# A change to a kernel

A Trainium2 kernel in Tile for eight cores. Each change is traced through the code before it is run; then its result is given, and at the end why.

## The inputs

The reference program's inputs, by name, type and shape, before any split over the cores:

~~~text
x: bfloat16 [32, 512, 64]
adj: bfloat16 [512, 512]
L0_gnn_weight_self: bfloat16 [64, 64]
L0_gnn_weight_neighbor: bfloat16 [64, 64]
L0_gnn_bias: bfloat16 [64]
L1_gnn_net_params: bfloat16 [8192]
L2_gnn_W: bfloat16 [64, 64]
L2_gnn_a: bfloat16 [128]
L3_gnn_Wh: bfloat16 [8, 64, 128]
L3_gnn_bh: bfloat16 [8, 128]
L3_gnn_W_out: bfloat16 [1024, 64]
L3_gnn_b_out: bfloat16 [64]
~~~

## The kernel

This version passes the check below.

~~~python
from concourse import mybir, bass
from concourse.masks import make_identity
F32 = mybir.dt.float32
BF = mybir.dt.bfloat16
F16 = mybir.dt.float16
AF = mybir.ActivationFunctionType
ALU = mybir.AluOpType
AX = mybir.AxisListType
P = 128
T = 4
N = 512
F = 64
H = 8
D = 128
NB = 4
BIG2 = -9000000000000000.0
BIG3 = -1e16
def input_shard_spec():
    return {"x": (("core_a", "core_b", "hbm"), None, None)}
def kernel(tc, ins, outs):
    nc = tc.nc
    V, S, G, PE = nc.vector, nc.scalar, nc.gpsimd, nc.tensor
    out = outs[0]
    with (
        tc.sbuf_pool(name="const", bufs=1) as cp,
        tc.sbuf_pool(name="state", bufs=1) as sp,
        tc.sbuf_pool(name="work", bufs=2) as wp,
        tc.sbuf_pool(name="small", bufs=4) as mp,
        tc.psum_pool(name="ps_s", bufs=4) as ps_s,
        tc.psum_pool(name="ps_a", bufs=2) as ps_a,
        tc.psum_pool(name="ps_o", bufs=1) as ps_o,
        tc.psum_pool(name="ps_h", bufs=1) as ps_h,
    ):
        S.preload_act_table_set("natural_log_exp_and_others")
        xin = cp.tile([P, NB, T, F], BF, name="xin")
        nc.sync.dma_start(out=xin[:], in_=ins["x"][:, :, :].rearrange("b (p t) f -> p b t f", t=T))
        adjn = wp.tile([P, T, N], BF, name="pts", bufs=4)
        nc.sync.dma_start(out=adjn[:], in_=ins["adj"][:, :].rearrange("(p t) m -> p t m", t=T))
        idf = cp.tile([P, P], F32, name="idf")
        make_identity(nc, idf[:])
        idb = cp.tile([P, P], BF, name="idb")
        G.tensor_copy(idb[:], idf[:])
        idh = cp.tile([P, P], F16, name="idh")
        G.tensor_copy(idh[:], idf[:])
        bWs = cp.tile([P, 2, F], BF, name="bWs")
        bWn = cp.tile([P, 2, F], BF, name="bWn")
        bW1 = cp.tile([P, 2, 2, F], BF, name="bW1")
        V.memset(bWs[:], 0.0)
        V.memset(bWn[:], 0.0)
        V.memset(bW1[:], 0.0)
        npv = ins["L1_gnn_net_params"][:].rearrange("(l f g) -> f l g", l=2, f=F)
        WhP = cp.tile([P, H // 2, D], BF, name="WhP")
        WhZ = cp.tile([P, H // 2, 2, D], BF, name="WhZ")
        G.memset(WhZ[:], 0.0)
        wv = ins["L3_gnn_Wh"][:, :, :].rearrange("(i two) c d -> two c i d", two=2)
        b0 = cp.tile([P, 2, F], BF, name="b0")
        V.memset(b0[:], 0.0)
        b0v = ins["L0_gnn_bias"][:].rearrange("(o f) -> o f", o=1)
        for h in range(2):
            sl = slice(h * F, (h + 1) * F)
            nc.sync.dma_start(out=bWs[sl, h, :], in_=ins["L0_gnn_weight_self"][:, :])
            nc.sync.dma_start(out=bWn[sl, h, :], in_=ins["L0_gnn_weight_neighbor"][:, :])
            nc.sync.dma_start(out=b0[0:1, h, :], in_=b0v)
        for h in range(2):
            nc.sync.dma_start(out=bW1[h * F:(h + 1) * F, :, h, :], in_=npv)
        W2d = cp.tile([F, 2, F], BF, name="W2d")
        for h in range(2):
            nc.sync.dma_start(out=W2d[:, h, :], in_=ins["L2_gnn_W"][:, :])
        a2 = cp.tile([F, 2], BF, name="a2")
        with nc.allow_non_contiguous_dma("small"):
            nc.sync.dma_start(out=a2[:], in_=ins["L2_gnn_a"][:].rearrange("(k f) -> f k", k=2))
        for h in range(2):
            nc.sync.dma_start(out=WhP[h * F:(h + 1) * F, :, :], in_=wv[h])
            nc.sync.dma_start(out=WhZ[h * F:(h + 1) * F, :, h, :], in_=wv[h])
        bhn = cp.tile([H, D], BF, name="bhn")
        nc.sync.dma_start(out=bhn[:], in_=ins["L3_gnn_bh"][:, :])
        Wout = cp.tile([P, H, F], BF, name="Wout")
        nc.sync.dma_start(out=Wout[:], in_=ins["L3_gnn_W_out"][:, :].rearrange("(h d) f -> d h f", h=H))
        bout = cp.tile([P, F], BF, name="bout")
        nc.sync.dma_start(out=bout[:], in_=ins["L3_gnn_b_out"][:].rearrange("(o f) -> o f", o=1).to_broadcast([P, F]))
        dum = cp.tile([P, 2 * P], BF, name="dum")
        V.memset(dum[:], 0.0)
        ones = cp.tile([P, P], BF, name="ones")
        V.memset(ones[:], 0.0)
        V.memset(ones[0:1, :], 1.0)
        eps = cp.tile([P, 1], F32, name="eps")
        V.memset(eps[:], 1e-5)
        adjv = adjn[:].rearrange("p t (q j) -> p t j q", j=T)
        adjT = cp.tile([P, T, N], BF, name="adjT")
        def transpose_adj():
            for j in range(T):
                pt = ps_s.tile([P, 2 * N], BF, name="pq")
                for t in range(T):
                    PE.transpose(pt[:, t * P:(t + 1) * P], adjv[:, t, j, :], idb[:])
                S.copy(adjT[:, j, :], pt[:, 0:N])
            for t in range(T):
                G.tensor_copy(adjp[:, t, :].rearrange("p (j q) -> p j q", j=T), adjv[:, t])
        adjp = cp.tile([P, T, N], BF, name="adjp")
        mask3 = wp.tile([P, T, N], F16, name="p", bufs=3)
        mask3b = cp.tile([P, T, N], BF, name="mask3b")
        adjm = cp.tile([P, T, N], BF, name="adjm")
        mb2 = cp.tile([P, T, N], BF, name="mb2")
        nid = cp.tile([P, P], BF, name="nid")
        W2T = cp.tile([P, 2, F], BF, name="W2T")
        wa1 = cp.tile([P, 2, N], F16, name="wa1")
        wa2 = cp.tile([P, 2, P], F16, name="wa2")
        bhT = cp.tile([P, H], F32, name="bhT")
        crow = cp.tile([P, T, F], BF, name="crow")
        M = cp.tile([P, H // 2, F], BF, name="M")
        A = cp.tile([P, H // 2, P], BF, name="A")
        G.memset(A[:], 0.0)
        G.memset(W2T[:], 0.0)
        G.memset(wa1[:], 0.0)
        G.memset(wa2[:], 0.0)
        rhs = [[cp.tile([P, 8, N], F16, name="rhs%d%d" % (k, e)) for e in range(2)] for k in range(2)]
        Z = [[cp.tile([P, N], BF, name="z%d%d" % (k, e)) for e in range(2)] for k in range(2)]
        def warm(n):
            ph = ps_h.tile([P, T, F], F32, name="ph")
            for _ in range(n):
                PE.matmul(ph[:].rearrange("p t f -> p (t f)"), dum[:, 0:P], dum[:], start=True, stop=True)
        def masks():
            V.tensor_scalar(mask3[:], adjp[:], 0.0, None, ALU.is_equal)
            V.tensor_scalar(nid[:], idf[:], BIG3, None, ALU.mult)
            for k in range(2):
                for e in range(2):
                    dst = slice(F, P) if e == 0 else slice(0, F)
                    rv = rhs[k][e][dst, :, :].rearrange("p (t o) n -> p t o n", o=2)
                    for o in range(2):
                        nc.sync.dma_start(out=rv[:, :, o, :], in_=mask3[o * F:(o + 1) * F, :, :])
                    lo = F if e == 0 else 0
                    G.tensor_copy(Z[k][e][dst, :].rearrange("p (k n) -> p k n", n=F),
                                  nid[dst, lo:lo + F].unsqueeze(1).to_broadcast([F, 8, F]))
            V.tensor_scalar(mb2[:], adjp[:], 0.0, BIG2, ALU.is_le, ALU.mult)
            V.tensor_scalar(mask3b[:], adjp[:], 0.0, None, ALU.is_equal)
        def setup_l2():
            pt = ps_s.tile([P, 2 * N], BF, name="pq")
            PE.transpose(pt[:, 0:F], W2d[:].rearrange("o k f -> o (k f)"), idb[0:F, 0:F])
            S.copy(W2T[0:F, 0, :], pt[0:F, 0:F])
            S.copy(W2T[F:P, 1, :], pt[F:P, 0:F])
            pa = ps_s.tile([P, N], F32, name="pq")
            PE.matmul(pa[:, 0:2], W2d[:].rearrange("o k f -> o (k f)"), a2[:], start=True, stop=True)
            wac = mp.tile([P, 2], F32, name="wac", bufs=1)
            S.copy(wac[:], pa[:, 0:2])
            for b in range(2):
                sl = slice(b * F, (b + 1) * F)
                G.tensor_copy(wa2[sl, b, :], wac[sl, 1:2].to_broadcast([F, P]))
                G.tensor_copy(wa1[sl, b, :], wac[sl, 0:1].to_broadcast([F, N]))
        bhb = cp.tile([P, H], BF, name="bhb")
        wt = cp.tile([P, N], BF, name="wt")
        def setup_l3():
            V.tensor_tensor(adjm[:], adjp[:], mask3b[:], ALU.add)
            pt = ps_a.tile([P, 2 * N], BF, name="pa")
            PE.transpose(pt[:, 0:H], bhn[:], idb[0:H, 0:H])
            S.copy(bhb[:], pt[:, 0:H])
            S.activation(bhT[:], pt[:, 0:H], AF.Copy, scale=0.99)
            yield
            pt = ps_a.tile([P, 2 * N], BF, name="pa")
            for i in range(H // 2):
                PE.transpose(pt[:, i * P:(i + 1) * P], WhP[:, i, :], idb[:])
            S.copy(wt[:], pt[:, 0:N])
            yield
            pa = ps_a.tile([P, N], F32, name="pa")
            for h in range(H):
                PE.matmul(pa[0:1, 0:F], bhb[:, h:h + 1], Wout[:, h, :], start=(h == 0), stop=(h == H - 1))
            G.memset(crow[:], 0.0)
            S.activation(crow[0:1], pa[0:1, 0:F].unsqueeze(1).to_broadcast([1, T, F]), AF.Copy, scale=0.01)
            yield
            pa = ps_a.tile([P, N], F32, name="pa")
            for h in range(H):
                w = wt[:, h * F:(h + 1) * F]
                PE.matmul(pa[0:F, h * F:(h + 1) * F], w, w, start=True, stop=True)
            S.copy(A[0:F].rearrange("c i d -> c (i d)"), pa[0:F, :])
            yield
            pa = ps_a.tile([P, N], F32, name="pa")
            for h in range(H):
                PE.matmul(pa[(h % 2) * F:(h % 2 + 1) * F, (h // 2) * F:(h // 2 + 1) * F], wt[:, h * F:(h + 1) * F],
                          Wout[:, h, :], start=True, stop=True)
            S.activation(M[:].rearrange("p i f -> p (i f)"), pa[:, 0:H // 2 * F], AF.Copy, scale=0.01)
            yield
        def ln_stats(xv, nb):
            st = mp.tile([P, nb * T, 6], F32, name="ln_s")
            mv = mp.tile([P, nb, T, 2], F32, name="ln_m")
            for b in range(nb):
                for t in range(T):
                    V.bn_stats(st[:, b * T + t, :], xv[:, b, t, :])
            for b in range(nb):
                for t in range(T):
                    V.bn_aggr(mv[:, b, t, :], st[:, b * T + t, :])
            return mv
        def ln_rstd(mv, nb):
            lv = mp.tile([P, nb, T], F32, name="ln_l")
            S.activation(lv[:], mv[:, :, :, 1], AF.Ln, bias=eps[:])
            r = mp.tile([P, nb, T], F32, name="ln_r")
            S.activation(r[:], lv[:], AF.Exp, scale=-0.5)
            return r
        def ln_center(xv, mv, E):
            c = wp.tile([P, T, F], F32, name="ln_c")
            E.tensor_tensor(c[:], xv, mv[:, :, 0:1].to_broadcast([P, T, F]), ALU.subtract)
            return c
        def ln_apply(c, r, hv):
            V.scalar_tensor_tensor(hv, c[:], 0.0, r.unsqueeze(2).to_broadcast([P, T, F]), ALU.max, ALU.mult)
        def layernorm(xv, hv):
            mv = ln_stats(xv, 2)
            c = [ln_center(xv[:, b], mv[:, b], (V, G)[b]) for b in range(2)]
            r = ln_rstd(mv, 2)
            for b in range(2):
                ln_apply(c[b], r[:, b], hv[:, :, b, :])
        def transpose_pair(src, dst, idn, dt):
            pt = ps_a.tile([P, 2 * N], dt, name="pa")
            for t in range(T):
                PE.transpose(pt[:, t * P:(t + 1) * P], src[:, t, :], idn[:])
            S.copy(dst[:], pt[:, 0:N])
        def normalise(u, dst):
            V.tensor_tensor(dst, u.po[:, :, 0:F], u.r[:].unsqueeze(2).to_broadcast([P, T, F]), ALU.mult)
        def adj_mul(h):
            pa = ps_a.tile([P, N], F32, name="pa")
            for j in range(T):
                PE.matmul(pa[:], h[:, j, :], adjT[:, j, :], start=(j == 0), stop=(j == T - 1))
            return pa
        xs = [[sp.tile([P, 2, T, F], F32, name="x%d_%d" % (i, k)) for i in (1, 2, 3)] for k in range(2)]
        st = {}
        def flat(v):
            return v.rearrange("p b f -> p (b f)")
        def prologue(k):
            xv = xin[:, 2 * k:2 * k + 2]
            x1, x2, x3 = xs[k]
            h = wp.tile([P, T, 2, F], F16, name="h")
            layernorm(xv, h)
            yield
            pa = adj_mul(h[:].rearrange("p t b f -> p t (b f)"))
            ts = wp.tile([P, N], F16, name="ts")
            S.copy(ts[:], pa[:])
            hT = wp.tile([P, N], F16, name="hT")
            transpose_pair(h[:].rearrange("p t b f -> p t (b f)"), hT, idh, F16)
            po = ps_s.tile([P, T, 2, F], F32, name="pq")
            for t in range(T):
                o, tl = flat(po[:, t]), slice(t * P, (t + 1) * P)
                PE.matmul(o, ones[:], flat(b0[:]), start=True, stop=False)
                PE.matmul(o, ts[:, tl], flat(bWn[:]), start=False, stop=False)
                PE.matmul(o, hT[:, tl], flat(bWs[:]), start=False, stop=True)
            yield
            V.tensor_tensor(x1[:], xv, po[:].rearrange("p t b f -> p b t f"), ALU.add)
            h = wp.tile([P, T, 2, F], F16, name="h")
            layernorm(x1, h)
            yield
            pa = adj_mul(h[:].rearrange("p t b f -> p t (b f)"))
            ts = wp.tile([P, N], F16, name="ts")
            S.copy(ts[:], pa[:])
            po = ps_s.tile([P, T, 2, F], F32, name="pq")
            for t in range(T):
                PE.matmul(flat(po[:, t]), ts[:, t * P:(t + 1) * P], flat(bW1[:, 0]), start=True, stop=True)
            z = wp.tile([P, T, P], BF, name="z")
            S.activation(z[:], po[:].rearrange("p t b f -> p t (b f)"), AF.Relu)
            yield
            pa = adj_mul(z)
            tz = wp.tile([P, N], BF, name="tz")
            S.copy(tz[:], pa[:])
            po = ps_s.tile([P, T, 2, F], F32, name="pq")
            for t in range(T):
                PE.matmul(flat(po[:, t]), tz[:, t * P:(t + 1) * P], flat(bW1[:, 1]), start=True, stop=True)
            yield
            for b in range(2):
                V.scalar_tensor_tensor(x2[:, b], po[:, :, b, :], 0.0, x1[:, b], ALU.max, ALU.add)
            h = wp.tile([P, T, 2, F], F16, name="h")
            layernorm(x2, h)
            yield
            hT = wp.tile([P, N], F16, name="hT2")
            transpose_pair(h[:].rearrange("p t b f -> p t (b f)"), hT, idh, F16)
            po = ps_s.tile([P, T, 2, F], F32, name="pq")
            for t in range(T):
                PE.matmul(flat(po[:, t]), hT[:, t * P:(t + 1) * P], flat(W2T[:]), start=True, stop=True)
            wh = wp.tile([P, 2, T, F + 1], F16, name="wh")
            G.memset(wh[:, :, :, F:F + 1], 1.0)
            S.copy(wh[:, :, :, 0:F].rearrange("p b t f -> p t b f"), po[:])
            st[k] = (hT, wh)
            yield
        tasks = {}
        def add(slot, fn, prio=3):
            tasks.setdefault(slot, []).append((prio, fn))
        taken = set()
        used = set()
        def free(g):
            while g in used:
                g += 1
            used.add(g)
            return g
        def window(g):
            while taken & {g, g + 1, g + 2}:
                g += 1
            taken.update((g, g + 1, g + 2))
            return g
        def add_back(u, g, rv, done, short=False):
            g = window(g)
            def av(ts):
                if 0 in ts:
                    u.po = ps_o.tile([P, T, F + 1], F32, name="po")
                for t in ts:
                    for j in range(T):
                        PE.matmul(u.po[:, t, :], u.pts[:, t * T + j, :], rv()[:, j, :], start=(j == 0), stop=(j == T - 1))
            def rec():
                u.r = mp.tile([P, T], F32, name="rec")
                V.reciprocal(u.r[:], u.po[:, :, F])
            if short:
                add(g, lambda: av(range(T)), 0)
                add(g + 1, rec, 0)
                add(g + 1, done, 2)
                return g
            add(g, lambda: av((0, 1)), 0)
            add(g + 1, lambda: av((2, 3)), 0)
            add(g + 2, rec, 0)
            add(g + 3, done, -1)
            return g
        def add_transpose(u, g, dma, lag=8, last=False):
            if dma:
                def go():
                    u.pts = wp.tile([P, T * T, P], F16, name="pts", bufs=4)
                    nc.sync.dma_start_transpose(out=u.pts[:], in_=u.p[:].rearrange("p t m -> p (t m)"))
                add(g, go, 2)
                return g + lag
            def half(v):
                if v == 0:
                    u.pts = wp.tile([P, T * T, P], F16, name="pts", bufs=4)
                pt = ps_s.tile([P, 2 * N], F16, name="pq")
                for c in range(8):
                    t, j = 2 * v + c // T, c % T
                    PE.transpose(pt[:, c * P:(c + 1) * P], u.p[:, t, j * P:(j + 1) * P], idh[:])
                u.pt = pt
                if last:
                    evac(v)
            def evac(v):
                pt = u.pt
                dv = u.pts[:, 8 * v:8 * v + 8, :].rearrange("p c n -> p (c n)")
                if v and last:
                    S.copy(dv[:, 0:N], pt[:, 0:N])
                    V.tensor_copy(dv[:, N:], pt[:, N:])
                elif v:
                    S.copy(dv, pt[:])
                else:
                    V.tensor_copy(dv, pt[:])
            if last:
                add(g, lambda: half(0))
                add(g + 2, lambda: half(1))
                return g + 3
            for v in range(2):
                add(g + 2 * v, lambda v=v: half(v))
                add(g + 2 * v, lambda v=v: evac(v))
            return g + 3
        class Obj:
            pass
        def soft(u, t):
            if t == 0:
                u.p = wp.tile([P, T, N], F16, name="p", bufs=3)
            pq = u.pq[t]
            sc = wp.tile([P, N], F32, name="lg", bufs=6)
            mx = mp.tile([P, 1], F32, name="mx", bufs=8)
            V.tensor_tensor_reduce(sc[:], pq[:], adjm[:, t, :], 1.0, -3.0e38, ALU.mult, ALU.max, mx[:])
            nm = mp.tile([P, 1], F32, name="nm", bufs=8)
            G.tensor_scalar(nm[:], mx[:], -1.0, None, ALU.mult)
            S.activation(u.p[:, t, :], sc[:], AF.Exp, bias=nm[:])
        LEAD = 2
        def l2_unit(b, g, dma):
            u = Obj()
            x2, x3 = xs[b // 2][1][:, b % 2], xs[b // 2][2][:, b % 2]
            def scores(t):
                hT = st[b // 2][0]
                if t == 0:
                    u.pq, u.p2 = {}, {}
                    u.lg = [wp.tile([P, N], F32, name="lg", bufs=6) for t in range(T)]
                    u.mx = mp.tile([P, T], F32, name="mx2")
                pq = u.pq[t] = ps_s.tile([P, N], F32, name="pq")
                PE.matmul(pq[:], hT[:, t * P:(t + 1) * P], wa1[:, b % 2, :], start=True, stop=False)
                PE.matmul(pq[:], wa2[:, b % 2, :], hT[:], start=False, stop=True)
            def top(t):
                V.tensor_tensor_reduce(u.lg[t][:], u.pq[t][:], mb2[:, t, :], 1.0, -3.0e38, ALU.add, ALU.max, u.mx[:, t:t + 1])
            def leaky(t):
                if t % 2:
                    V.scalar_tensor_tensor(u.lg[t][:], u.lg[t][:], 0.2, u.lg[t][:], ALU.mult, ALU.max)
            def mid():
                m2 = mp.tile([P, T], F32, name="m2")
                V.scalar_tensor_tensor(m2[:], u.mx[:], 0.2, u.mx[:], ALU.mult, ALU.max)
                u.nm = mp.tile([P, T], F32, name="m1")
                V.tensor_scalar(u.nm[:], m2[:], -1.0, None, ALU.mult)
                u.p = wp.tile([P, T, N], F16, name="p", bufs=3)
            def ex(t):
                S.activation(u.p[:, t, :], u.lg[t][:], AF.Exp, bias=u.nm[:, t:t + 1])
                if t % 2 == 0:
                    p2 = wp.tile([P, N], F16, name="p2", bufs=2)
                    S.activation(p2[:], u.lg[t][:], AF.Exp, bias=u.nm[:, t:t + 1], scale=0.2)
                    u.p2[t] = p2
            def larger(t):
                V.tensor_tensor(u.p[:, t, :], u.p[:, t, :], u.p2[t][:], ALU.max)
            def done():
                u.hp = wp.tile([P, T, F], F32, name="hp")
                normalise(u, u.hp[:])
                u.mn = wp.tile([P, T, F], F32, name="mn")
                V.tensor_scalar(u.mn[:], u.hp[:], 0.0, None, ALU.min)
            def done2():
                S.activation(u.mn[:], u.mn[:], AF.Exp)
                V.scalar_tensor_tensor(x3, u.hp[:], 0.0, x2, ALU.max, ALU.add)
            def done3():
                V.scalar_tensor_tensor(x3, u.mn[:], -1.0, x3, ALU.add, ALU.add)
            for t in range(T):
                add(g + t - LEAD, lambda t=t: scores(t), 1)
                add(g + t, lambda t=t: top(t), 1)
                add(g + t, lambda t=t: leaky(t), 2)
                add(g + T + t, lambda t=t: ex(t), 1)
                if t % 2 == 0:
                    add(g + T + t + 2, lambda t=t: larger(t), -1)
                if t:
                    add(g + t, lambda: warm(2), 4)
            add(g + T - 1, mid, 2)
            gb = add_back(u, add_transpose(u, g + 2 * T, dma, (3, 5, 7, 8)[b]), lambda: st[b // 2][1][:, b % 2], done, True)
            add(gb + 2, done2, 0)
            add(gb + 3, done3, -1)
            return gb + 3
        Bs = {}
        def l3_start(bi, g, gaps):
            B = Bs[bi] = Obj()
            B.x3 = xs[bi // 2][2][:, bi % 2]
            B.R = rhs[bi % 2]
            def s0():
                B.h = wp.tile([P, T, F + 1], F16, name="h3", bufs=3)
                G.memset(B.h[:, :, F:F + 1], 1.0)
                B.mv = ln_stats(B.x3.unsqueeze(1), 1)
            def s0b():
                B.c = ln_center(B.x3, B.mv[:, 0], V if bi == 0 else G)
                B.r = ln_rstd(B.mv, 1)
            def s0c():
                ln_apply(B.c, B.r[:, 0], B.h[:, :, 0:F])
                B.hh = wp.tile([P, T, 2, F], F16, name="hh")
                (V if bi == 0 else G).tensor_copy(B.hh[:], B.h[:, :, 0:F].unsqueeze(2).to_broadcast([P, T, 2, F]))
            def s1():
                B.hT = wp.tile([P, N], F16, name="hT3")
                transpose_pair(B.hh[:].rearrange("p t b f -> p t (b f)"), B.hT, idh, F16)
                for e in range(2):
                    sl = slice(e * F, (e + 1) * F)
                    nc.sync.dma_start(out=B.R[e][sl, :, :], in_=B.hT[sl, :].unsqueeze(1).to_broadcast([F, 8, N]))
                B.cat = wp.tile([P, H, N], BF, name="cat")
                B.oT = [wp.tile([P, N], F16, name="oT", bufs=8) for i in range(H // 2)]
                B.on = {}
            add(g, s0)
            add(g + gaps[0], s0b)
            add(g + gaps[1], s0c)
            B.ready = free(g + gaps[2])
            add(B.ready, s1, 0 if bi == 0 else 3)
        def l3_q(bi, i, g):
            B = Bs[bi]
            def go():
                pa = ps_a.tile([P, N], F32, name="pa")
                PE.matmul(pa[:], A[:, i, :], B.hT[:], start=True, stop=True)
                B.zs = wp.tile([P, N], BF, name="zs")
                S.copy(B.zs[:], pa[:])
            def put(e, c):
                sl, cl = slice(e * F, (e + 1) * F), slice(c * N // 2, (c + 1) * N // 2)
                G.tensor_copy(Z[i % 2][e][sl, cl], B.zs[sl, cl])
            lim = max(g - 6, B.ready + 1)
            while g in used:
                g -= 1
            assert g >= lim
            used.add(g)
            add(g, go)
            for k in range(4):
                add(g + 2 + k // 2, lambda k=k: put(k // 2, k % 2), 2)
        def head_unit(bi, hd, g, dma):
            B = Bs[bi]
            u = Obj()
            u.pq = {}
            i, e = hd // 2, hd % 2
            def scores(t):
                zz = Z[i % 2][e]
                pq = u.pq[t] = ps_s.tile([P, N], F32, name="pq")
                for o in range(2):
                    blk = 2 * t + o
                    PE.matmul(pq[o * F:(o + 1) * F, :], zz[:, blk * F:(blk + 1) * F], B.R[e][:, blk, :], start=True, stop=True)
            def done():
                if e == 0:
                    B.on[i] = wp.tile([P, T, 2, F], F16, name="on")
                normalise(u, B.on[i][:, :, e, :])
            def ot():
                u.pt = ps_a.tile([P, 2 * N], F16, name="pa")
                for t in range(T):
                    PE.transpose(u.pt[:, t * P:(t + 1) * P], B.on[i][:, t].rearrange("p b f -> p (b f)"), idh[:])
            def ot2():
                V.tensor_copy(B.oT[i][:], u.pt[:, 0:N])
            def wh(k):
                pa = ps_a.tile([P, N], F32, name="pa")
                PE.matmul(pa[:], WhZ[:, i, k, :], B.oT[i][:], start=True, stop=True)
                S.activation(B.cat[:, 2 * i + k, :], pa[:], AF.Relu, bias=bhT[:, 2 * i + k:2 * i + k + 1], scale=0.99)
            def h2():
                if i == 0:
                    B.ph = ps_h.tile([P, T, F], F32, name="ph")
                    PE.matmul(B.ph[:].rearrange("p t f -> p (t f)"), ones[:], crow[:].rearrange("p t f -> p (t f)"), start=True, stop=False)
                for t in range(T):
                    tl = slice(t * P, (t + 1) * P)
                    PE.matmul(B.ph[:, t, :], B.oT[i][:, tl], M[:, i, :], start=False, stop=False)
                    for k in range(2):
                        PE.matmul(B.ph[:, t, :], B.cat[:, 2 * i + k, tl], Wout[:, 2 * i + k, :], start=False, stop=(i == H // 2 - 1 and t == T - 1 and k == 1))
            if e == 0:
                l3_q(bi, i, g - 6)
            for t in range(T):
                add(g + t - t % 2 - LEAD, lambda t=t: scores(t), 1)
                add(g + t, lambda t=t: soft(u, t), 1)
            gb = add_transpose(u, g + T - 1, dma)
            gb = add_back(u, gb, lambda: B.h, done)
            if e == 1:
                gb = free(gb + 5)
                add(gb, ot, 0)
                add(gb + 2, ot2, -1)
                for k in range(2):
                    gb = free(gb + 3 - 2 * k)
                    add(gb, lambda k=k: wh(k))
                gb += 4
                add(gb, h2)
            return gb
        def out_pre(bi, g):
            B = Bs[bi]
            def hi():
                B.hl = wp.tile([P, T, 2, 2, F], BF, name="hl", bufs=1)
                if bi == NB - 1:
                    S.copy(B.hl[:, :, 0, :, :], B.ph[:].unsqueeze(2).to_broadcast([P, T, 2, F]))
                else:
                    S.copy(B.hl[:, :, 0, 0, :], B.ph[:])
            def lo():
                hl = B.hl
                B.hv = wp.tile([P, T, F + 1], BF, name="hv")
                G.memset(B.hv[:, :, F:F + 1], 1.0)
                if bi == NB - 1:
                    V.tensor_tensor(hl[:, :, 1, :, :], B.ph[:].unsqueeze(2).to_broadcast([P, T, 2, F]), hl[:, :, 0, :, :], ALU.subtract)
                else:
                    V.tensor_tensor(hl[:, :, 1, 0, :], B.ph[:], hl[:, :, 0, 0, :], ALU.subtract)
                    G.tensor_copy(hl[:, :, :, 1, :], hl[:, :, :, 0, :])
                G.tensor_tensor(B.hv[:, :, 0:F], hl[:, :, 0, 0, :], bout[:].unsqueeze(1).to_broadcast([P, T, F]), ALU.add)
                B.t = {}
            def tr(k):
                x = B.t[k] = wp.tile([P, N], BF, name="t%d" % k, bufs=1)
                pt = ps_a.tile([P, 2 * N], BF, name="pa")
                for t in range(T):
                    off = (1, 0, 2)[k] * F
                    PE.transpose(pt[:, t * P:(t + 1) * P], B.hl[:, t].rearrange("p k o f -> p (k o f)")[:, off:off + P], idb[:])
                B.pt = pt
            def tr2(k):
                (V.tensor_copy if k == 1 else S.copy)(B.t[k][:], B.pt[:, 0:N])
            add(g + 1, hi, 2)
            add(g + 3, lo, -1)
            g += 4
            for k in range(3):
                g = free(g + (k == 0))
                add(g, lambda k=k: tr(k))
                g += 1
                add(g, lambda k=k: tr2(k), 2)
            return g + 1
        def out_unit(bi, g, dma, ob):
            B = Bs[bi]
            u = Obj()
            u.pq = {}
            def scores(t):
                pq = u.pq[t] = ps_s.tile([P, N], F32, name="pq")
                tl = slice(t * P, (t + 1) * P)
                PE.matmul(pq[:], nid[:], mask3b[:, t, :], start=True, stop=False)
                PE.matmul(pq[:], B.t[0][:, tl], B.t[1][:], start=False, stop=False)
                PE.matmul(pq[:], B.t[0][:, tl], B.t[2][:], start=False, stop=True)
            def done():
                y = wp.tile([P, T, F], F32, name="y", bufs=1)
                normalise(u, y[:])
                yl = wp.tile([P, T, F], F32, name="yl", bufs=1)
                E = V if bi == NB - 1 else G
                add(gb + 4, lambda: V.scalar_tensor_tensor(yl[:], y[:], 0.01, y[:], ALU.mult, ALU.max))
                add(gb + 5, lambda: E.tensor_tensor(ob.rearrange("p (t f) -> p t f", t=T), yl[:], B.x3, ALU.add))
            for t in range(T):
                add(g + t - t % 2 - LEAD, lambda t=t: scores(t), 1)
                add(g + t, lambda t=t: soft(u, t), 1)
            gb = add_transpose(u, g + T - 1, dma, last=bi == NB - 1)
            gb = add_back(u, gb, lambda: B.hv, done)
            return gb + 3
        pros = [prologue(0), prologue(1)]
        def pre():
            warm(20)
            next(pros[0])
            transpose_adj()
            for k in (0, 1, 2, 1, 0, 3, 0, 1, 0, 1, 0, 1, 0):
                if k < 2:
                    next(pros[k])
                    warm(3)
                elif k == 2:
                    masks()
                else:
                    setup_l2()
        obs = [sp.tile([P, NB - 1, T * F], BF, name="ob0"), sp.tile([P, 1, T * F], BF, name="ob1")]
        evs = [sp.tile([P, 8, NB - 1, T * F], BF, name="ev0"), sp.tile([P, 8, 1, T * F], BF, name="ev1")]
        ov = out[:, :, :].rearrange("(r b) (p t) f -> p r b (t f)", b=NB, t=T)
        for i in (1, 4):
            add(LEAD + i, lambda: next(pros[1]))
        rest = setup_l3()
        for _ in range(5):
            add(free(LEAD + 4), lambda: next(rest))
        g = LEAD
        x3_ready = {}
        for b in range(NB):
            x3_ready[b] = l2_unit(b, g, True)
            g += T
        l3_start(0, x3_ready[0], (0, 1, 2))
        g = Bs[0].ready + 7
        ready = {}
        for b in range(NB):
            for hd in range(H):
                dma = b < NB - 1 or hd < 6
                for o in [o for o in ready if ready[o] <= g - LEAD]:
                    del ready[o]
                    out_unit(o, g, dma, obs[0][:, o, :])
                    g += T
                if hd == 3 and b < NB - 1:
                    l3_start(b + 1, g, (1, 4, 6))
                last = head_unit(b, hd, g, dma)
                g += T
            if b == NB - 1 and ready:
                (o,) = ready
                g = max(g, ready.pop(o) + LEAD)
                out_unit(o, g, False, obs[0][:, o, :])
            ready[b] = out_pre(b, last)
        g = ready[NB - 1] + LEAD
        out_unit(NB - 1, g, False, obs[1][:, 0, :])
        ET = mybir.EngineType
        with tc.manual_schedule(engines={ET.PE, ET.DVE, ET.Activation, ET.Pool}):
            pre()
            slot = 0
            while slot <= max(tasks):
                for _, fn in sorted(tasks.get(slot, ()), key=lambda z: z[0]):
                    fn()
                slot += 1
        for k, (b0_, nb) in enumerate(((0, NB - 1), (NB - 1, 1))):
            ev = evs[k]
            with tc.collective(replica_groups=[list(range(8))], shared_outs=[ev[:]], sems=1) as cc:
                (recv,) = cc.sems
                cc.remote_dma_broadcast_einops(ev[:].rearrange("p r b f -> p r (b f)"), obs[k][:].rearrange("p b f -> p (b f)"),
                                               remote_sem=recv, repeat="R p f -> S p R f")
                cc.wait_inc(recv, 16, acquire=[ev[:]])
            for b in range(nb):
                nc.sync.dma_start(out=ov[:, :, b0_ + b, :], in_=ev[:, :, b, :])
~~~

## The check

Each version is built for the chip and then run in the instruction-level simulator with its race detector on. The run must end, and the outputs must be finite and agree with the reference within bounds. A version can fail by a data race, a semaphore race, a deadlock, NaN or inf, wrong values, a read of memory that it has not written, or a refusal by the build. The simulator fills memory that was never written with NaN and refuses most reads of bytes that still belong to an earlier tile. Tile gives a tile its slot at its first write; tiles of one tag take their slots in the order in which the code first writes them, while other ready work may be reordered; a deadlock over slots is found when the kernel is built. The race detector takes semaphore waits and drains, with what follows from them, as order. Queue order serves between TensorE's matmuls and transposes, except in the row-tile case below; on another engine it does not order a compute instruction's write after an earlier compute instruction's read, whatever the distance. It also counts as data races, when nothing orders them, two engines on one PSUM bank and 32-partition quadrant, reads included; two matmuls from different row tiles of one tiling mode into one bank and quadrant; and two Pool instructions in which different Q7 cores both read or both write the same 16 partitions, the cores being counted from each operand's start partition. A wait on an engine's compute instruction covers its earlier compute instructions. Most reads of SBUF or PSUM bytes last written under another tensor's name are refused, padding included.

## Change 1, to the kernel above

~~~diff
--- before.py
+++ after.py
@@ -431,7 +431,10 @@
                 (V if bi == 0 else G).tensor_copy(B.hh[:], B.h[:, :, 0:F].unsqueeze(2).to_broadcast([P, T, 2, F]))
             def s1():
                 B.hT = wp.tile([P, N], F16, name="hT3")
-                transpose_pair(B.hh[:].rearrange("p t b f -> p t (b f)"), B.hT, idh, F16)
+                if bi == 0:
+                    transpose_pair(B.hh[:].rearrange("p t b f -> p t (b f)"), B.hT, idh, F16)
+                else:
+                    nc.sync.dma_start_transpose(out=B.hT[:].rearrange("c (t n) -> c t n", t=T), in_=B.hh[:].rearrange("p t b f -> p (t b f)"))
                 for e in range(2):
                     sl = slice(e * F, (e + 1) * F)
                     nc.sync.dma_start(out=B.R[e][sl, :, :], in_=B.hT[sl, :].unsqueeze(1).to_broadcast([F, 8, N]))
@@ -441,8 +444,10 @@
             add(g, s0)
             add(g + gaps[0], s0b)
             add(g + gaps[1], s0c)
-            B.ready = free(g + gaps[2])
-            add(B.ready, s1, 0 if bi == 0 else 3)
+            B.ready = g + gaps[2] + (0 if bi == 0 else 7)
+            if bi == 0:
+                used.add(B.ready)
+            add(g + gaps[2], s1, 0 if bi == 0 else 1.5)
         def l3_q(bi, i, g):
             B = Bs[bi]
             def go():
@@ -503,46 +508,67 @@
             gb = add_transpose(u, g + T - 1, dma)
             gb = add_back(u, gb, lambda: B.h, done)
             if e == 1:
-                gb = free(gb + 5)
-                add(gb, ot, 0)
-                add(gb + 2, ot2, -1)
+                if dma:
+                    add(gb + 4, lambda: nc.sync.dma_start_transpose(
+                        out=B.oT[i][:].rearrange("c (t n) -> c t n", t=T), in_=B.on[i][:].rearrange("p t b f -> p (t b f)")), 1)
+                    gb += 10
+                else:
+                    gb = free(gb + 5)
+                    add(gb, ot, 0)
+                    add(gb + 2, ot2, -1)
+                    gb += 3
                 for k in range(2):
-                    gb = free(gb + 3 - 2 * k)
+                    gb = free(gb + k)
                     add(gb, lambda k=k: wh(k))
                 gb += 4
                 add(gb, h2)
             return gb
         def out_pre(bi, g):
             B = Bs[bi]
+            last = bi == NB - 1
             def hi():
-                B.hl = wp.tile([P, T, 2, 2, F], BF, name="hl", bufs=1)
-                if bi == NB - 1:
-                    S.copy(B.hl[:, :, 0, :, :], B.ph[:].unsqueeze(2).to_broadcast([P, T, 2, F]))
+                B.hl = wp.tile([P, 6 * T * F], BF, name="hl", bufs=1)
+                B.tt = wp.tile([P, 3, T, P], BF, name="tt", bufs=1)
+                B.t = [B.tt[:, k].rearrange("c t n -> c (t n)") for k in range(3)]
+                if last:
+                    B.hv4 = B.hl[:, 0:4 * T * F].rearrange("p (t k o f) -> p t k o f", t=T, k=2, o=2)
+                    B.hi = B.hv4[:, :, 0, 0, :]
+                    S.copy(B.hv4[:, :, 0, :, :], B.ph[:].unsqueeze(2).to_broadcast([P, T, 2, F]))
                 else:
-                    S.copy(B.hl[:, :, 0, 0, :], B.ph[:])
+                    B.hv6 = B.hl[:].rearrange("p (k t o f) -> p k t o f", k=3, t=T, o=2)
+                    B.hi = B.hv6[:, 1, :, 0, :]
+                    S.copy(B.hi, B.ph[:])
             def lo():
-                hl = B.hl
                 B.hv = wp.tile([P, T, F + 1], BF, name="hv")
                 G.memset(B.hv[:, :, F:F + 1], 1.0)
-                if bi == NB - 1:
-                    V.tensor_tensor(hl[:, :, 1, :, :], B.ph[:].unsqueeze(2).to_broadcast([P, T, 2, F]), hl[:, :, 0, :, :], ALU.subtract)
+                if last:
+                    V.tensor_tensor(B.hv4[:, :, 1, :, :], B.ph[:].unsqueeze(2).to_broadcast([P, T, 2, F]), B.hv4[:, :, 0, :, :], ALU.subtract)
+                    value()
                 else:
-                    V.tensor_tensor(hl[:, :, 1, 0, :], B.ph[:], hl[:, :, 0, 0, :], ALU.subtract)
-                    G.tensor_copy(hl[:, :, :, 1, :], hl[:, :, :, 0, :])
-                G.tensor_tensor(B.hv[:, :, 0:F], hl[:, :, 0, 0, :], bout[:].unsqueeze(1).to_broadcast([P, T, F]), ALU.add)
-                B.t = {}
+                    V.tensor_tensor(B.hv6[:, 2, :, 0, :], B.ph[:], B.hi, ALU.subtract)
+            def dup(i):
+                to, fr = (((1, 1), (1, 0)), ((0, 0), (1, 0)), ((2, 1), (2, 0)), ((0, 1), (2, 0)))[i]
+                G.tensor_copy(B.hv6[:, to[0], :, to[1], :], B.hv6[:, fr[0], :, fr[1], :])
+            def value():
+                G.tensor_tensor(B.hv[:, :, 0:F], B.hi, bout[:].unsqueeze(1).to_broadcast([P, T, F]), ALU.add)
+            def tr_dma():
+                nc.sync.dma_start_transpose(out=B.tt[:].rearrange("c k t n -> c (k t) n"), in_=B.hl[:])
             def tr(k):
-                x = B.t[k] = wp.tile([P, N], BF, name="t%d" % k, bufs=1)
-                pt = ps_a.tile([P, 2 * N], BF, name="pa")
+                B.pt = ps_a.tile([P, 2 * N], BF, name="pa")
                 for t in range(T):
                     off = (1, 0, 2)[k] * F
-                    PE.transpose(pt[:, t * P:(t + 1) * P], B.hl[:, t].rearrange("p k o f -> p (k o f)")[:, off:off + P], idb[:])
-                B.pt = pt
+                    PE.transpose(B.pt[:, t * P:(t + 1) * P], B.hv4[:, t].rearrange("p k o f -> p (k o f)")[:, off:off + P], idb[:])
             def tr2(k):
-                (V.tensor_copy if k == 1 else S.copy)(B.t[k][:], B.pt[:, 0:N])
+                (V.tensor_copy if k == 1 else S.copy)(B.t[k], B.pt[:, 0:N])
             add(g + 1, hi, 2)
             add(g + 3, lo, -1)
             g += 4
+            if not last:
+                for i in range(4):
+                    add(g - 1 + i, lambda i=i: dup(i))
+                add(g + 3, value)
+                add(g + 3, tr_dma, 1)
+                return g + 10
             for k in range(3):
                 g = free(g + (k == 0))
                 add(g, lambda k=k: tr(k))
@@ -557,8 +583,8 @@
                 pq = u.pq[t] = ps_s.tile([P, N], F32, name="pq")
                 tl = slice(t * P, (t + 1) * P)
                 PE.matmul(pq[:], nid[:], mask3b[:, t, :], start=True, stop=False)
-                PE.matmul(pq[:], B.t[0][:, tl], B.t[1][:], start=False, stop=False)
-                PE.matmul(pq[:], B.t[0][:, tl], B.t[2][:], start=False, stop=True)
+                PE.matmul(pq[:], B.t[0][:, tl], B.t[1], start=False, stop=False)
+                PE.matmul(pq[:], B.t[0][:, tl], B.t[2], start=False, stop=True)
             def done():
                 y = wp.tile([P, T, F], F32, name="y", bufs=1)
                 normalise(u, y[:])
@@ -608,8 +634,8 @@
                     del ready[o]
                     out_unit(o, g, dma, obs[0][:, o, :])
                     g += T
-                if hd == 3 and b < NB - 1:
-                    l3_start(b + 1, g, (1, 4, 6))
+                if hd == 2 and b < NB - 1:
+                    l3_start(b + 1, g, (1, 4, 5))
                 last = head_unit(b, hd, g, dma)
                 g += T
             if b == NB - 1 and ready:
~~~

### Trace

1. Hunks in order.
- `s1`: for `bi > 0`, `B.hT` (tag hT3, 2 slots) is filled by a DMA transpose of `B.hh` instead of PE plus ACT.
- `B.ready`: now `g + gaps[2] + 7` for `bi > 0`; `s1` is queued at `g + gaps[2]`, priority 1.5.
- `head_unit`: `B.oT[i]` is filled by a DMA transpose of `B.on[i]` when `dma`; otherwise the old `ot`/`ot2`.
- `out_pre`: `hl` becomes flat [128, 1536] BF; tags t0, t1 and t2 become one `tt` [128, 3, 4, 128]; non-last batches get four Pool `dup` copies and one DMA transpose.
- `out_unit`: `B.t[1]` and `B.t[2]` are already access patterns.
- Main loop: `l3_start` moves to `hd == 2`, gaps (1, 4, 5).

2. `s1` shapes. Input [128, 512], output `"c (t n) -> c t n"` [128, 4, 128]. The existing `pts` call has the same form: input [128, 2048], output [128, 16, 128], where chunk `t*T+j` holds the transpose of columns chunk×128. So hT[c, t, n] = hh[n, t·128+c], which is what `transpose_pair` put at `t*P`. F16 is two bytes, the destination is SBUF, 128 is a multiple of 16, and SP is an HWDGE queue. These satisfy the constraints in the Trainium skill's DMA page. Closed.

3. Do transposes on different streams corrupt each other? The same page warns about two transposing streams in flight together. Every transpose here, old and new, is on `nc.sync`, so there is one stream. The R DMAs read `B.hT` after the transpose on the same queue; queue order would not order them, but Tile tracks hT as write-then-read and supplies the wait. Closed.

4. `s1` against its producers. `s0c` is at g+4, `s1` at g+5, so `hh` is written first. For bi = 0, ready is 16+2 = 18, `used.add(18)`; the five `setup_l3` slots are 6 to 10, so 18 matches the old `free`. Heads begin at 25, hd 2 at 33. x3 of batch 1: the transpose slot is 14, `add_back` starts at 14+5 = 19, `done3` about 22, before slot 33. Batches 2 and 3 start later still.

5. Can `assert g >= lim` in `l3_q` fire? bi = 1: `s1` 38, ready 45; hd 0 of batch 1 is at 57, so g = 51 and lim = max(45, 46) = 46. Pair 0 of batch 0: hd 1 at 29, back at 32+8 = 40, plus 10 gives wh slots 50 and 51. So 51 and 50 are used and 49 is free (the batch's `l3_q` slots are 19, 27, 35, 43, bar small shifts). 49 ≥ 46. Each later pair uses three slots in eight, so a run of six used slots does not form. `go` comes after `s1` (49 > 38). Z is overwritten by `put` near g−6 while the pair two earlier issued its last scores near g−12. Closed.

6. The head path. `done` is at gb+3, the DMA at gb+4, wh at gb+10 and gb+11, `h2` four later. Input `(t b f)` of `on` and output [128, 4, 128] agree with the old per-t PE transposes; both are F16. The lambda captures `B` and `i`, locals that do not change. `on` has 2 slots, and its third user comes sixteen slots after the first; oT has 8 slots for four per batch.

7. Does `h2` of i=2 still precede i=3 in batch 3, where hd 7 takes the short PE path? With hd 7 at G: hd 5's window is G−8+11 = G+3..5. hd 6 asks for G+2 and moves to G+6..8; hd 7 asks for G+6 and moves to G+9..11. i=2: wh at G+13 and G+14, `h2` G+18. i=3: `free(G+14)` gives G+15 or later, +3, wh G+18 and G+19, `h2` about G+23. The accumulation order stands.

8. `ph` has one slot. `lo` of batch b is at h2+3 = G+29; the next batch's first `h2` is at G+8+26 = G+34. The new `value` and `dup` read `hl`, not `ph`, so nothing extends its life. Closed.

9. Layout of `hl`. Old t0 took columns F..F+127, [hi; lo]; t1 [hi; hi]; t2 [lo; lo]. New `(k t o f)`: `hi` writes (1,0) and `lo` writes (2,0). Dups: (1,1)←(1,0), (0,0)←(1,0), (2,1)←(2,0), (0,1)←(2,0). So k=0 is [hi; lo], k=1 [hi; hi], k=2 [lo; lo]. All 1536 columns are written before `tr_dma`. The transpose output `"c k t n -> c (k t) n"` is 12 blocks, matching 1536/128. Values agree.

10. Order there: with h2 at g0, `hi` g0+1, `lo` g0+3 (priority −1, before `dup(0)` at 3), last dup g0+6, `tr_dma` g0+7, return g0+14. Scores start no earlier than that. The dups are Pool SBUF copies on all 128 partitions from partition 0, with every core in its own sixteen; none reads another Pool output. The last batch reads only the 1024 columns `hv4` covers, and `value()` runs inside `lo` after `hi`. `B.t` is made of views built before the write; a slot arrives at the first write, so this is legal.

11. Could single-slot `tt` or `hl` deadlock? Batch 0 (hd 7 at G0): h2 G0+26, ready G0+40. Its out_unit needs g ≥ G0+42; hd 2 of batch 2 is G0+44. Batch 1 writes `tt` at G0+32+33 = G0+65, after those scores. Batch 2's out scores run near G2+40..44; batch 3's `tt` is written near G2+36+28. In each case the readers are emitted before the next first write. No cycle.

12. `(o,) = ready` needs one entry. ready[0] goes in batch 2, ready[1] in batch 3 (hd 0 is near G1+40, hd 1 near G1+44), and ready[2] = G2+40 exceeds hd 7 at G2+36. Exactly one is left.

13. Space, in bytes per partition at 32-byte padding. const: 9920 up to eps, five adjacency tiles 20480, nid to A 5152, rhs 32768, Z 4096, bhb and wt 1056 = 73472. state: 12288+2048+16384 = 30720. work before: pts 16384, p 12288, seven two-slot tags 14336, wh 2112, lg 12288, p2/hp/mn 6144, h3 1632, hh/hT3 4096, cat 16384, oT 8192, on 2048, hl 2048, hv 1088, t 3072, y/yl 2048 = 104160. small: 2336. Total 210688. `hl` grows by 1024 and `tt` replaces 3072 with 3072: 211712. The Trainium skill's SBUF page gives about 208 KiB, 212992 bytes, so 1280 remain.

14. PSUM: only `pa` users disappear, and their waits on ACT and DVE go with them. The transposes at the end precede the collective: ob0 depends on out_unit(2), which writes it at a later slot than that of the last oT DMA transpose of batch 3, and Tile serialises transposes against remote sends.

15. Weighed: no fault found. The riskiest new access is the `tt` transpose over the dup-built `hl`, closed by the dup table and `add(g + 3, tr_dma, 1)` after the last dup; next is the 1280-byte margin. The forecast is a pass.

Verdict before the run: it passes the check (chance of passing: 84 in 100).

### Result

The version was refused by the build.

~~~text
ValueError: Not enough space for pool "small" with 2.28125 kb per partition, max_allocated=0 in MemoryType.SB. There was 1.375 kb per partition left
Pool allocated at kernel.py:35
~~~

## Trying a fix

The message says that pool "small" needs 2.28125 kb, 2336 bytes, and that 1.375 kb, 1408 bytes, was left: 928 short. Line 35 opens the pools. The line `B.hl = wp.tile([P, 6 * T * F], BF, name="hl", bufs=1)` set it off: `hl` grows from 2048 to 3072 bytes, while `tt` takes exactly the 3072 of the three old tags. Before it, 2432 were left, 96 to spare. Step 13 omits `zs`, two slots of 1024, and so finds room. A repair must free 928 bytes and keep the six-block `hl`. The tag `z` holds two slots of the same size and dtype, used only in the prologues' fourth step, inside `pre()`. Giving `zs` that tag frees 2048 and takes no buffer from the pipelines.

~~~diff
--- before.py
+++ after.py
@@ -454,5 +454,5 @@
                 pa = ps_a.tile([P, N], F32, name="pa")
                 PE.matmul(pa[:], A[:, i, :], B.hT[:], start=True, stop=True)
-                B.zs = wp.tile([P, N], BF, name="zs")
+                B.zs = wp.tile([P, N], BF, name="z")
                 S.copy(B.zs[:], pa[:])
             def put(e, c):
~~~

The space left before "small" rises from 1408 to 3456 bytes, above 2336. Both `z` tiles are written and read within `pre()`, before the first `l3_q` at about slot 19, and `zs` is written whole by `S.copy` before Pool reads it, so sharing brings no slot cycle and no stale read. What remains is a second fault that the refusal hid, in the new transposes or their slots; none shows in a recount of these, so a pass is likelier. Chance of passing: 82 in 100.

The patched version passed the check.

The run confirms that the pools fit and that the check then passes, on the simulator only and not on a chip. The patch cures the fault for the check. It keeps the whole change and gives up only the separate slots of `zs`. One correction: `z` is not "used only in the prologues' fourth step": the fifth reads it, in `adj_mul(z)`, also inside `pre()`.

## Why change 1 failed

The slots of all tags in all SBUF pools that are open at the same time, as these are, must fit one partition together; the Trainium skill's SBUF page gives about 208 KiB of it as usable. By the printed tiles the version needs 213760 bytes, above 212992, and the message implies a further 160 that those tiles do not account for. Before the change, the smaller `hl` kept the same pools inside the limit.

On a chip. The build refuses this version, so no program exists and nothing reaches a chip.

The trace in hindsight. Step 13 went wrong. Its `work` list leaves out `B.zs = wp.tile([P, N], BF, name="zs")` in `l3_q`, a tag of 1024 bytes in the pool's default two slots, 2048 in all. Old `work` is therefore 106208, not 104160, and the new total is 213760 instead of 211712. "so 1280 remain" becomes an overrun of 768, even before the further 160 bytes that the message implies.

The list was taken as complete without going through every `wp.tile` call; reading `l3_q` for tags, which step 5 had already visited for its slots, would have shown the missing one.

Step 15 then rested on that margin as its second risk. Steps 4 to 10, on slots and layouts, do not bear on the refusal, and the patched version passed with those lines unchanged.

To carry over. When a change enlarges a buffer in a kernel whose SBUF total is close to the limit, list every tile call of every pool by tag, helper closures included, with its slot count, before trusting a margin smaller than one tag.
